# A change to a kernel

A Trainium2 kernel in raw Bass for eight cores. Each change is traced through the code before it is run; then its result is given, and at the end why.

## The inputs

From the reference program:

~~~python
kernel_name = 'mk_prb_d1_jaxref_1024_5067e7'
def setup_inputs(seed: int = 0):
    np.random.seed(seed)
    _w = jnp.asarray
    def _L0_attn_setup():
        import jax, jax.numpy as jnp
        import numpy as np
        B, S, D = (4, 2048, 1024)
        H, K = (16, 64)
        EPS = 0.001
        key = jax.random.key(seed)
        ks = jax.random.split(key, 11)
        s = 0.02
        return {'x': jax.random.normal(ks[0], (B, S, D), jnp.float32), 'Wq': jax.random.normal(ks[1], (D, H, K), jnp.float32) * s, 'bq': jnp.zeros((H, K), jnp.float32), 'Wk': jax.random.normal(ks[2], (D, H, K), jnp.float32) * s, 'bk': jnp.zeros((H, K), jnp.float32), 'Wv': jax.random.normal(ks[3], (D, H, K), jnp.float32) * s, 'bv': jnp.zeros((H, K), jnp.float32), 'Wo': jax.random.normal(ks[4], (H, K, D), jnp.float32) * s, 'bo': jnp.zeros((D,), jnp.float32), 'gamma': jnp.ones((D,), jnp.float32), 'beta': jnp.zeros((D,), jnp.float32)}
    _L0_attn_in = _L0_attn_setup()
    def _L0_ffn_setup():
        import jax, jax.numpy as jnp
        import numpy as np
        FF_DIM = 2048
        TOP_K = 2
        key = jax.random.key(seed)
        k1, k2, k3, k4 = jax.random.split(key, 4)
        B, S, D, E, F = (2, 2048, 1024, 8, FF_DIM)
        std = 0.006
        return {'x': jax.random.normal(k1, (B, S, D), dtype=jnp.float32), 'gate_w': jax.random.normal(k2, (D, E), dtype=jnp.float32) * 0.02, 'gate_up_w': jax.random.normal(k3, (E, D, 2 * F), dtype=jnp.float32) * std, 'down_w': jax.random.normal(k4, (E, F, D), dtype=jnp.float32) * std}
    _L0_ffn_in = _L0_ffn_setup()
    _d = {
        "L0_attn_x": _L0_attn_in["x"],
        "L0_attn_Wq": _L0_attn_in["Wq"],
        "L0_attn_bq": _L0_attn_in["bq"],
        "L0_attn_Wk": _L0_attn_in["Wk"],
        "L0_attn_bk": _L0_attn_in["bk"],
        "L0_attn_Wv": _L0_attn_in["Wv"],
        "L0_attn_bv": _L0_attn_in["bv"],
        "L0_attn_Wo": _L0_attn_in["Wo"],
        "L0_attn_bo": _L0_attn_in["bo"],
        "L0_attn_gamma": _L0_attn_in["gamma"],
        "L0_attn_beta": _L0_attn_in["beta"],
        "L0_ffn_gate_w": _L0_ffn_in["gate_w"],
        "L0_ffn_gate_up_w": _L0_ffn_in["gate_up_w"],
        "L0_ffn_down_w": _L0_ffn_in["down_w"],
    }
    _x0 = _d["L0_attn_x"]
    _d["L0_attn_x"] = jax.random.normal(jax.random.fold_in(jax.random.key(seed), 1), (2, 8192, 1024), dtype=_x0.dtype)
    del _x0
    return _d
~~~

## The kernel

This version passes the check below. Parts that the changes do not touch are left out, as marked.

~~~python
import numpy as np
from contextlib import ExitStack
import concourse.bass as bass
import concourse.mybir as mybir
from concourse.bass_utils import run_bass_kernel_spmd
F32 = mybir.dt.float32
BF16 = mybir.dt.bfloat16
I32 = mybir.dt.int32
U8 = mybir.dt.uint8
AF = mybir.ActivationFunctionType
ALU = mybir.AluOpType
AX = mybir.AxisListType
D = 1024
DC = 8
EXPERTS = 8
FF = 2048
FC = 16
EXP_BIAS = -20.0
S = 8192
Q = 2048
NT = S // 128
TQ = Q // 128
NCH = S // 512
OCH = Q // 512
NP = 8
NQB = Q // 512
KC = S // 128
STEPS = NQB * KC
NSTEP = NP * STEPS
BT = 256
NBK = (2 * Q + EXPERTS * (BT - 1)) // BT
NJ = Q // BT
NPIECE = 12
NRING = 12
PAST_END = 65536.0
NPC = 12 * EXPERTS
RC_J, RC_B, RC_P = 0, EXPERTS * NJ, EXPERTS * NJ + NBK * EXPERTS
RC_I = RC_P + NPIECE
RC_N = RC_I + EXPERTS
N_RO = 41
def expert_steps():
    st = []
    for b in range(NBK):
        st.append(("gu", b, 0))
        if b:
            st.append(("dn", b - 1, 0))
        st += [("gu", b, u) for u in range(1, 8)]
    return st + [("dn", NBK - 1, 0)]
def weight_pieces():
    out = []
    for kind, b, u in expert_steps():
        out += [(b, u)] if kind == "gu" else [(b, 8 + j) for j in range(4)]
    return out
# ... lines 54 to 62 left out
    at, done = [], 0
# ... lines 64 to 68 left out
SIDE = side_work()
def gen_a(m, q):
    p, c = m // NCH, m % NCH
    if p == 0:
        return c
    return NCH + (NCH + OCH) * (p - 1) + (2 * c + q if c < OCH else OCH + c)
def chunk_loads(m):
    first = NCH + (m - NCH) % 3
    return (m - first) // 3 + 1
def build_program():
    nc = bass.Bass("TRN2", target_bir_lowering=False)
    d_x = nc.dram_tensor("x", [S, D], F32, kind="ExternalInput").ap()
    d_wq = nc.dram_tensor("wq", [NP, 128, D], F32, kind="ExternalInput").ap()
    d_wk = nc.dram_tensor("wk", [NP, 128, D], F32, kind="ExternalInput").ap()
    d_wv = nc.dram_tensor("wv", [NP, 128, D], F32, kind="ExternalInput").ap()
    d_wo = nc.dram_tensor("wo", [128, DC * D], F32, kind="ExternalInput").ap()
    d_bqr = nc.dram_tensor("bq_r", [128, NP], F32, kind="ExternalInput").ap()
    d_bkr = nc.dram_tensor("bk_r", [128, NP], F32, kind="ExternalInput").ap()
    d_bvr = nc.dram_tensor("bv_r", [NP, 128, 128], F32, kind="ExternalInput").ap()
    d_bo = nc.dram_tensor("bo", [1, D], F32, kind="ExternalInput").ap()
    d_gw = nc.dram_tensor("gatew_r", [128, DC * EXPERTS], F32, kind="ExternalInput").ap()
    d_gam = nc.dram_tensor("gamma_rep", [128, D], F32, kind="ExternalInput").ap()
    d_bet = nc.dram_tensor("beta_rep", [128, D], F32, kind="ExternalInput").ap()
    d_gup = nc.dram_tensor("gate_up", [EXPERTS, 128, 32, DC * 128], F32, kind="ExternalInput").ap()
    d_dwn = nc.dram_tensor("down", [EXPERTS, 128, FC * D], F32, kind="ExternalInput").ap()
    d_tri = nc.dram_tensor("tri", [128, 256], F32, kind="ExternalInput").ap()
    d_rc = nc.dram_tensor("rconst", [128, RC_N], F32, kind="ExternalInput").ap()
    d_idn = nc.dram_tensor("ident", [128, 128], F32, kind="ExternalInput").ap()
    d_one = nc.dram_tensor("ones", [1, 128], F32, kind="ExternalInput").ap()
    d_xnT = nc.dram_tensor("xnT", [NCH, 128, DC * 512], BF16, kind="Internal").ap()
    d_wsc = nc.dram_tensor("wsc", [EXPERTS * 128 * NPIECE, 4 * D], BF16, kind="Internal").ap()
    d_xno = nc.dram_tensor("xno", [Q, D], BF16, kind="Internal").ap()
    d_xs = nc.dram_tensor("xs", [NBK * BT, D], BF16, kind="Internal").ap()
    d_y = nc.dram_tensor("y", [NBK * BT, D], F32, kind="Internal").ap()
    d_out = nc.dram_tensor("out", [Q, D], F32, kind="ExternalOutput").ap()
    with ExitStack() as ctx:
        en = ctx.enter_context
        def sb(name, n, dt, parts=128):
            return en(nc.sbuf_tensor(name, [parts, n], dt))
# ... lines 108 to 123 left out
        rden = sb("rden", 8, F32)
        idxa = sb("idxa", TQ, I32)
        idxb = sb("idxb", TQ, I32)
        wta = sb("wta", TQ, F32)
        wtb = sb("wtb", TQ, F32)
        widx = sb("widx", NBK * NPIECE, I32)
        arena = en(nc.sbuf_tensor("arena", [128, 196928], U8))
        abase = nc.lookup_mls(arena).memorylocations[0].addr
        def at(name, n, dt, off):
            return nc.alloc_sbuf_tensor_at(name, [128, n], dt, offset=abase + off)
# ... lines 134 to 156 left out
        prod = at("prod", TQ * EXPERTS, F32, ro + 6144)
# ... lines 158 to 167 left out
        cmpb = at("cmpb", NBK * EXPERTS, F32, ro + 7424)
        tri = at("tri_s", 256, BF16, ro + 8192)
        rcon = at("rcon", RC_N, F32, ro + 8704)
        zero = at("zero", D, BF16, ro + 10240)
        xown = at("xown", 2 * D, BF16, ro + 12288)
        wob = at("wob", DC * D, BF16, 180544)
        yf = at("yf", 2 * D, F32, 0)
# ... lines 175 to 181 left out
        silb = at("silb", 2 * 512, F32, 65856)
        yst = at("yst", 2 * D, F32, 69952)
        ring = at("ring", NRING * 4 * D, BF16, 82240)
        base = at("base", 2 * D, F32, 0)
        yga = at("yga", 2 * D, F32, 8192)
        ygb = at("ygb", 2 * D, F32, 16384)
        psA = en(nc.psum_tensor("psA", [128, 2048], F32))
        psB = en(nc.psum_tensor("psB", [128, 1024], F32))
        psK = en(nc.psum_tensor("psK", [128, 512], F32))
        psV = en(nc.psum_tensor("psV", [128, 512], F32))
        def sem(name):
            return en(nc.semaphore(name))
# ... lines 194 to 205 left out
        d_ow = [sem("d_ow%d" % i) for i in range(2)]
        d_xb = [sem("d_xb%d" % i) for i in range(3)]
        d_w = [sem("d_w%d" % i) for i in range(NRING)]
        d_yw = [sem("d_yw%d" % i) for i in range(2)]
        d_ga = [sem("d_ga%d" % i) for i in range(2)]
        d_gb = [sem("d_gb%d" % i) for i in range(2)]
        d_ba = [sem("d_ba%d" % i) for i in range(2)]
        d_fo = [sem("d_fo%d" % i) for i in range(2)]
        t_tr = sem("t_tr")
        t_k = sem("t_k")
        t_v = sem("t_v")
# ... lines 217 to 236 left out
        a_y = sem("a_y")
# ... lines 238 to 247 left out
        v_ro = sem("v_ro")
# ... lines 249 to 255 left out
        v_out = sem("v_out")
        v_hid = sem("v_hid")
        v_y0 = sem("v_y0")
        v_c1 = sem("v_c1")
        v_cmb = sem("v_cmb")
        acc = [psB[:, 0:512], psB[:, 512:1024], psK[:], psV[:]]
        def xslot(n):
            return xst[:, (n % 12) * D:(n % 12 + 1) * D]
        def xn_tile(n):
            return ctxb[:, n * D:(n + 1) * D] if n < TQ else xnb[:, (n % 3) * D:(n % 3 + 1) * D]
        def chunk(m):
            return xnT[:, (m % 3) * DC * 512:(m % 3 + 1) * DC * 512]
        def chunk3(m):
            return chunk(m).rearrange("p (c n) -> p c n", c=DC)
        def weights(p, which):
            o = ((p % 2) * 3 + which) * D
            return wqkv[:, o:o + D]
        def v_chunk(p, c):
            return vx[p % 2][:].rearrange("p (k h o) -> p k h o", k=KC, h=2)[:, 4 * c:4 * c + 4, :, 0:64]
        def wo_out(t, half):
            if t % 2 == 0:
                return psB[:, half * 512:(half + 1) * 512]
            return (psK if half == 0 else psV)[:]
        def prog_sync(E):
            def load_tile(n):
                if n >= 12:
                    E.wait_ge(a_nm, n - 11)
                E.dma_start(out=xslot(n), in_=d_x[n * 128:(n + 1) * 128, :]).then_inc(d_xl[n % 12], 16)
            def store_chunk(c):
                E.wait_ge(a_ev, 4 * c + 4)
                E.dma_start(out=d_xnT[c], in_=chunk(c)).then_inc(d_st[c % 3], 16)
# ... lines 287 to 292 left out
            for m in range(NCH, NP * NCH):
# ... lines 294 to 296 left out
                if m - 3 < NCH:
                    E.wait_ge(d_st[m % 3], 16 * ((m - 3) // 3 + 1))
                    if m - 3 < OCH:
                        E.wait_ge(t_q, m - 2)
                E.wait_ge(t_k, gen_a(m - 3, 1 if (m - 3) % NCH < OCH and m - 3 >= NCH else 0) + 1)
                E.wait_ge(t_v, m - 2)
                E.dma_start(out=chunk(m), in_=d_xnT[c]).then_inc(d_xt[m % 3], 16)
# ... lines 304 to 314 left out
            def load_block(b):
                E.dma_start_transpose(
                    out=xtb[:, (b % 3) * DC * BT:(b % 3 + 1) * DC * BT].rearrange("p (c n) -> p c n", c=DC),
                    in_=d_xs[b * BT:(b + 1) * BT, :]).then_inc(d_xb[b % 3], 16)
            def store_block(b):
                E.wait_ge(v_y0, b + 1)
                E.dma_start(out=d_y[b * BT:b * BT + 128, :], in_=yst[:, 0:D]).then_inc(d_yw[0], 16)
                E.wait_ge(a_y, b + 1)
                E.dma_start(out=d_y[b * BT + 128:(b + 1) * BT, :], in_=yst[:, D:2 * D]).then_inc(d_yw[1], 16)
            for b in range(NBK):
                if b >= 3:
                    E.wait_ge(t_gu, 8 * (b - 2))
                load_block(b)
                if b >= 2:
                    store_block(b - 2)
            store_block(NBK - 2)
            for i in range(2):
                E.wait_ge(d_ow[i], 16 * TQ // 2)
            for t in range(2):
                E.dma_start(out=base[:, t * D:(t + 1) * D], in_=d_out[t * 128:(t + 1) * 128, :]).then_inc(d_ba[t], 16)
            store_block(NBK - 1)
            for t in range(2, TQ):
                E.wait_ge(d_fo[t % 2], 16 * (t // 2))
                E.dma_start(out=base[:, (t % 2) * D:(t % 2 + 1) * D],
                            in_=d_out[t * 128:(t + 1) * 128, :]).then_inc(d_ba[t % 2], 16)
            for i in range(2):
                E.wait_ge(d_yw[i], 16 * NBK)
                E.wait_ge(d_ga[i], 16 * TQ // 2)
                E.wait_ge(d_gb[i], 16 * TQ // 2)
                E.wait_ge(d_ba[i], 16 * TQ // 2)
                E.wait_ge(d_fo[i], 16 * TQ // 2)
        def prog_gpsimd(E):
            def load_weights(p):
                for i, src in enumerate((d_wq, d_wk, d_wv)):
                    E.dma_start(out=weights(p, i), in_=src[p]).then_inc(d_w0[p % 2], 16)
                E.dma_start(out=bvr[:, (p % 2) * 128:(p % 2 + 1) * 128], in_=d_bvr[p]).then_inc(d_w0[p % 2], 16)
# ... lines 351 to 357 left out
            E.dma_start(out=tri[:], in_=d_tri).then_inc(d_pre, 16)
            E.dma_start(out=rcon[:], in_=d_rc).then_inc(d_pre, 16)
            load_weights(1)
            E.wait_ge(a_nm, TQ)
# ... lines 362 to 365 left out
            E.dma_start(out=d_xs.rearrange("(p n) d -> p n d", p=128),
                        in_=zero[:].unsqueeze(1).to_broadcast([128, NBK * BT // 128, D])).then_inc(d_z, 16)
            E.wait_ge(v_ro, N_RO)
            E.wait_ge(d_xn, 16)
            E.wait_ge(d_z, 16)
            for t in range(TQ):
# ... lines 372 to 376 left out
                for idx in (idxa, idxb):
                    E.indirect_dma_start(
                        out=d_xs, out_offset=bass.IndirectOffsetOnAxis(ap=idx[:, t:t + 1], axis=0),
                        in_=xo, in_offset=None).then_inc(d_sx[t % 2], 16)
            k = 0
            for p in range(NP - 1):
                if p + 2 < NP:
                    E.wait_ge(t_k, gen_a(NCH * p + NCH - 1, 0) + 1)
# ... lines 385 to 406 left out
            def load_piece(i):
                b, pc = pieces[i]
                if i >= NRING:
                    ob, op = pieces[i - NRING]
                    if op < 8:
                        E.wait_ge(t_gu, 8 * ob + op + 1)
                    else:
                        E.wait_ge(t_dp, 4 * ob + op - 8 + 1)
                sl = i % NRING
                E.indirect_dma_start(
                    out=ring[:, sl * 4 * D:(sl + 1) * 4 * D], out_offset=None, in_=d_wsc,
                    in_offset=bass.IndirectOffsetOnAxis(ap=widx[:, b * NPIECE + pc:b * NPIECE + pc + 1], axis=0),
                    bounds_check=last_row, oob_is_err=False).then_inc(d_w[sl], 16)
            for i in range(4):
                E.wait_ge(d_pc[i], 16 * NPC // 4)
# ... lines 422 to 430 left out
            def add_beta(t):
                E.wait_ge(d_o[t % 2], 16 * (t // 2 + 1))
                if t >= 2:
                    E.wait_ge(d_ow[t % 2], 16 * (t // 2))
                E.tensor_tensor(out=outst[:, (t % 2) * D:(t % 2 + 1) * D], in0=xre[:, (t % 2) * D:(t % 2 + 1) * D],
                                in1=betr[:], op=ALU.add).then_inc(g_xb, 1)
            add_beta(0)
            add_beta(1)
            for t in range(TQ):
                E.wait_ge(v_out, t + 1)
                E.dma_start(out=d_out[t * 128:(t + 1) * 128, :],
                            in_=outst[:, (t % 2) * D:(t % 2 + 1) * D]).then_inc(d_ow[t % 2], 16)
                if t + 2 < TQ:
                    add_beta(t + 2)
            for i in range(NRING, len(pieces)):
                load_piece(i)
            for i in range(2):
                E.wait_ge(d_yw[i], 16 * NBK)
            for t in range(TQ):
                if t >= 2:
                    E.wait_ge(v_cmb, t - 1)
                for idx, dst, landed in ((idxa, yga, d_ga), (idxb, ygb, d_gb)):
                    E.indirect_dma_start(
                        out=dst[:, (t % 2) * D:(t % 2 + 1) * D], out_offset=None, in_=d_y,
                        in_offset=bass.IndirectOffsetOnAxis(ap=idx[:, t:t + 1], axis=0)).then_inc(landed[t % 2], 16)
        def prog_tensor(E):
            def transpose_tile(n):
                E.wait_ge(a_nm, n + 1)
                if n >= 2:
                    E.wait_ge(a_ev, n - 1)
                o = (n % 2) * 1024
                for c in range(DC):
                    mm = E.matmul(psA[:, o + c * 128:o + (c + 1) * 128], xn_tile(n)[:, c * 128:(c + 1) * 128], idn[:],
                                  start=(c % 4 == 0), stop=(c % 4 == 3))
                mm.then_inc(t_tr, 1)
            def k_part(p, m, c):
                return E.matmul(psK[:], weights(p, 1)[:, c * 128:(c + 1) * 128], chunk3(m)[:, c, :],
                                start=(c == 0), stop=(c == DC - 1))
            def q_part(p, m, c, ps):
                return E.matmul(ps, weights(p, 0)[:, c * 128:(c + 1) * 128], chunk3(m)[:, c, :],
                                start=(c == 0), stop=(c == DC - 1))
            def v_part(p, m, j, c):
                return E.matmul(psV[:, j * 128:(j + 1) * 128], chunk3(m)[:, c, j * 128:(j + 1) * 128],
                                weights(p, 2)[:, c * 128:(c + 1) * 128],
                                start=(j == 0 and c == 0), stop=(j == 3 and c == DC - 1))
            def first_k(m):
                E.wait_ge(a_ev, 4 * m + 4)
                if m:
                    E.wait_ge(v_k, m)
                for c in range(DC):
                    mm = k_part(0, m, c)
                mm.then_inc(t_k, 1)
            def first_v(m):
                if m:
                    E.wait_ge(v_v, m)
                for j in range(4):
                    for c in range(DC):
                        mm = v_part(0, m, j, c)
                mm.then_inc(t_v, 1)
# ... lines 490 to 606 left out
            def project_out(t):
                E.wait_ge(a_ct, t + 1)
                if t >= 2:
                    E.wait_ge(v_y, t - 1)
                for half in range(2):
                    for c in range(DC):
                        E.matmul(wo_out(t, half), ctxt[:, (t % 2) * D + c * 128:(t % 2) * D + (c + 1) * 128],
                                 wob[:, c * D + half * 512:c * D + half * 512 + 512], start=(c == 0), stop=False)
                    mm = E.matmul(wo_out(t, half), onesb[:], bob[0:1, half * 512:half * 512 + 512],
                                  start=False, stop=True)
                mm.then_inc(t_wo, 1)
# ... lines 618 to 663 left out
        def prog_scalar(E):
            def chunk_rstd(c):
                E.wait_ge(v_ag, 4 * c + 4)
                var = mv[:].rearrange("p (n o) -> p n o", o=2)[:, 4 * c:4 * c + 4, 1]
                E.activation(lnt[:, 4 * c:4 * c + 4], var, AF.Ln, bias=constv[:, 0:1]).then_inc(a_ln, 1)
                E.wait_ge(a_ln, c + 1)
                E.activation(rstd[:, 4 * c:4 * c + 4], lnt[:, 4 * c:4 * c + 4], AF.Exp, scale=-0.5).then_inc(a_rs, 1)
            def normalise(n):
                if n % 4 == 0:
                    E.wait_ge(v_nr, n // 4 + 1)
                if n - 3 >= TQ:
                    E.wait_ge(t_tr, n - 2)
                E.activation(xn_tile(n), xslot(n), AF.Identity, bias=nmr[:, n:n + 1],
                             scale=rstd[:, n:n + 1]).then_inc(a_nm, 1)
            def evacuate_tile(n):
                m = n // 4
                E.wait_ge(t_tr, n + 1)
                if n % 4 == 0 and m >= 3:
                    E.wait_ge(d_st[m % 3], 16 * (m // 3))
                    E.wait_ge(t_k, m - 2)
                    E.wait_ge(t_v, m - 2)
                    E.wait_ge(t_lg, min(m - 2, OCH))
                E.activation(chunk3(m)[:, :, (n % 4) * 128:(n % 4 + 1) * 128],
                             psA[:, (n % 2) * 1024:(n % 2 + 1) * 1024].rearrange("p (c n) -> p c n", c=DC),
                             AF.Copy).then_inc(a_ev, 1)
# ... lines 689 to 700 left out
            for g in range(NSTEP):
                E.wait_ge(t_s, g + 1)
                E.activation(pt[:, (g % 4) * 1024:(g % 4 + 1) * 1024], psA[:, (g % 2) * 1024:(g % 2 + 1) * 1024],
                             AF.Exp, bias=EXP_BIAS, scale=0.125).then_inc(a_exp, 1)
            def evacuate_ctx(t):
                E.wait_ge(t_ct, t + 1)
                if t >= 2:
                    E.wait_ge(t_wo, t - 1)
                else:
                    E.wait_ge(t_pv, NSTEP)
                E.activation(ctxt[:, (t % 2) * D:(t % 2 + 1) * D], psA[:, (t % 2) * 1024:(t % 2 + 1) * 1024],
                             AF.Copy).then_inc(a_ct, 1)
            def normalise_own(t):
                E.wait_ge(d_o[t % 2], 16 * (t // 2 + 1))
                if t >= 2:
                    E.wait_ge(v_out, t - 1)
                E.activation(yf[:, (t % 2) * D:(t % 2 + 1) * D], xre[:, (t % 2) * D:(t % 2 + 1) * D], AF.Identity,
                             bias=nmr[:, t:t + 1], scale=rstd[:, t:t + 1]).then_inc(a_xf, 1)
            def second_rstd(t):
                i = t % 2
                E.wait_ge(v_ag2, t + 1)
                E.activation(lnt2[:, i:i + 1], mv2[:, 2 * i + 1:2 * i + 2], AF.Ln,
                             bias=constv[:, 1:2]).then_inc(a_ln2, 1)
                E.wait_ge(a_ln2, t + 1)
                E.activation(rstd2[:, i:i + 1], lnt2[:, i:i + 1], AF.Exp, scale=-0.5).then_inc(a_rs2, 1)
            evacuate_ctx(0)
            normalise_own(0)
# ... lines 728 to 735 left out
            for kind, b, u in expert_steps():
# ... lines 737 to 742 left out
                                 psA[:, (n % 2) * 1024:(n % 2) * 1024 + 512], AF.Silu).then_inc(a_sil, 1)
                else:
                    E.wait_ge(t_dp, 4 * (b + 1))
                    if b:
                        E.wait_ge(d_yw[1], 16 * b)
                    E.activation(yst[:, D:D + 512], acc[2], AF.Copy)
                    E.activation(yst[:, D + 512:2 * D], acc[3], AF.Copy).then_inc(a_y, 1)
            for t in range(TQ):
                E.wait_ge(v_cmb, t + 1)
                E.dma_start(out=d_out[t * 128:(t + 1) * 128, :],
                            in_=base[:, (t % 2) * D:(t % 2 + 1) * D]).then_inc(d_fo[t % 2], 16)
        def prog_vector(E):
            def tile_stats(n):
                E.wait_ge(d_xl[n % 12], 16 * (n // 12 + 1))
                so = (n % 2) * 12
                E.bn_stats(stats[:, so:so + 6], xslot(n)[:, 0:512])
                E.bn_stats(stats[:, so + 6:so + 12], xslot(n)[:, 512:1024]).then_inc(v_bn, 1)
            def tile_moments(n):
                so = (n % 2) * 12
                E.wait_ge(v_bn, n + 1)
                E.bn_aggr(mv[:, 2 * n:2 * n + 2], stats[:, so:so + 12]).then_inc(v_ag, 1)
            def evacuate_k(m):
                p, c = m // NCH, m % NCH
                E.wait_ge(t_k, gen_a(m, 0) + 1)
                E.tensor_scalar(out=kt[p % 2][:, c * 512:(c + 1) * 512], in0=psK[:], scalar1=bkr[:, p:p + 1],
                                scalar2=None, op0=ALU.add).then_inc(v_k, 1)
            def evacuate_q(m):
                p, c = m // NCH, m % NCH
                E.wait_ge(t_k, gen_a(m, 1) + 1)
                E.tensor_scalar(out=qt_[p % 2][:, c * 512:(c + 1) * 512], in0=psK[:], scalar1=bqr[:, p:p + 1],
                                scalar2=None, op0=ALU.add).then_inc(v_k, 1)
            def evacuate_first_q(c):
                E.wait_ge(t_q, c + 1)
                E.tensor_scalar(out=qt_[0][:, c * 512:(c + 1) * 512], in0=psB[:, 512:1024], scalar1=bqr[:, 0:1],
                                scalar2=None, op0=ALU.add).then_inc(v_q, 1)
            def evacuate_v(m):
                p, c = m // NCH, m % NCH
                E.wait_ge(t_v, m + 1)
                E.tensor_tensor(out=v_chunk(p, c), in0=psV[:].rearrange("p (j h o) -> p j h o", j=4, h=2),
                                in1=bvr[:, (p % 2) * 128:(p % 2 + 1) * 128].rearrange("p (h o) -> p h o", h=2)
                                .unsqueeze(1).to_broadcast([128, 4, 2, 64]), op=ALU.add).then_inc(v_v, 1)
            def by_token(t):
                return t[:].rearrange("p (t e) -> p t e", e=EXPERTS)
            def per_token(t):
                return t[:].unsqueeze(2).to_broadcast([128, TQ, EXPERTS])
            def route_logits():
                E.wait_ge(t_lg, OCH)
                lg = psB[:, 0:128].rearrange("p (t e) -> p t e", e=EXPERTS)
                E.tensor_reduce(pmax[:], lg, AX.X, ALU.max).then_inc(v_ro, 1)
                E.wait_ge(v_ro, 1)
                E.tensor_tensor(out=by_token(lgm), in0=lg, in1=per_token(pmax), op=ALU.subtract).then_inc(v_lg, 1)
            def route_choose():
                n = 1
                numbers = rcon[:, RC_I:RC_N].unsqueeze(1).to_broadcast([128, TQ, EXPERTS])
                E.wait_ge(a_rx, 1)
                for k in range(2):
                    src = el if k == 0 else rest
                    chosen = mask if k == 0 else sel
                    E.tensor_reduce(pmax[:], by_token(src), AX.X, ALU.max).then_inc(v_ro, 1)
                    n += 1
                    E.wait_ge(v_ro, n)
                    E.tensor_tensor(out=by_token(prod), in0=by_token(src), in1=per_token(pmax),
                                    op=ALU.is_equal).then_inc(v_ro, 1)
                    n += 1
                    E.wait_ge(v_ro, n)
                    E.scalar_tensor_tensor(out=by_token(prod), in0=by_token(prod), scalar=-100.0, in1=numbers,
                                           op0=ALU.mult, op1=ALU.add).then_inc(v_ro, 1)
                    n += 1
                    E.wait_ge(v_ro, n)
                    E.tensor_reduce(psm[:], by_token(prod), AX.X, ALU.min).then_inc(v_ro, 1)
                    n += 1
                    E.wait_ge(v_ro, n)
                    E.tensor_tensor(out=by_token(chosen), in0=by_token(prod), in1=per_token(psm),
                                    op=ALU.is_equal).then_inc(v_ro, 1)
                    n += 1
                    E.wait_ge(v_ro, n)
                    if k == 0:
                        E.scalar_tensor_tensor(out=rest[:], in0=mask[:], scalar=-4.0, in1=el[:],
                                               op0=ALU.mult, op1=ALU.add).then_inc(v_ro, 1)
                        n += 1
                        E.wait_ge(v_ro, n)
                E.tensor_add(mask[:], mask[:], sel[:]).then_inc(v_ro, 1)
                n += 1
                E.wait_ge(v_ro, n)
                E.tensor_copy(maskb[:], mask[:]).then_inc(v_mk, 1)
                E.tensor_mul(routw[:], mask[:], el[:]).then_inc(v_ro, 1)
                n += 1
                E.wait_ge(v_ro, n)
                E.tensor_reduce(psm[:], by_token(routw), AX.X, ALU.add).then_inc(v_ro, 1)
                n += 1
                E.wait_ge(v_ro, n)
                E.reciprocal(psm[:], psm[:]).then_inc(v_ro, 1)
                n += 1
                E.wait_ge(v_ro, n)
                E.tensor_tensor(out=by_token(routw), in0=by_token(routw), in1=per_token(psm),
                                op=ALU.mult).then_inc(v_ro, 1)
                n += 1
                return n
            def route_slots(n):
# ... lines 842 to 887 left out
                E.tensor_tensor(out=by_token(posm), in0=by_token(rank),
                                in1=boff[:].unsqueeze(1).to_broadcast([128, TQ, EXPERTS]),
                                op=ALU.add).then_inc(v_ro, 1)
                n += 1
                E.wait_ge(v_ro, n)
# ... lines 893 to 897 left out
                E.scalar_tensor_tensor(out=ebs[:, 1:NBK], in0=same[:, 1:NBK], scalar=PAST_END, in1=eb[:, 1:NBK],
                                       op0=ALU.mult, op1=ALU.add).then_inc(v_ro, 1)
                n += 1
                E.wait_ge(v_ro, n)
                E.tensor_tensor(out=widx[:].rearrange("p (b s) -> p b s", s=NPIECE),
                                in0=ebs[:].unsqueeze(2).to_broadcast([128, NBK, NPIECE]),
                                in1=rcon[:, RC_P:RC_I].unsqueeze(1).to_broadcast([128, NBK, NPIECE]),
                                op=ALU.add).then_inc(v_ro, 1)
                n += 1
                E.wait_ge(v_ro, n)
# ... lines 908 to 911 left out
                E.tensor_reduce(pmax[:], by_token(posm), AX.X, ALU.max)
                E.tensor_reduce(psm[:], by_token(posm), AX.X, ALU.add).then_inc(v_ro, 1)
                n += 1
                E.wait_ge(v_ro, n)
# ... lines 916 to 921 left out
                E.tensor_scalar(out=idxb[:], in0=psm[:], scalar1=-1.0, scalar2=None, op0=ALU.add)
                E.tensor_mul(prod[:], prod[:], routw[:]).then_inc(v_ro, 1)
                n += 1
                E.wait_ge(v_ro, n)
                E.tensor_reduce(wta[:], by_token(prod), AX.X, ALU.add).then_inc(v_ro, 1)
                n += 1
                E.wait_ge(v_ro, n)
                E.tensor_sub(prod[:], routw[:], prod[:]).then_inc(v_ro, 1)
                n += 1
                E.wait_ge(v_ro, n)
                E.tensor_reduce(wtb[:], by_token(prod), AX.X, ALU.add).then_inc(v_ro, 1)
                assert n + 1 == N_RO
            E.memset(constv[:, 0:1], 1e-5)
            E.memset(constv[:, 1:2], 1e-3).then_inc(v_cst, 1)
            E.memset(zero[:], 0.0).then_inc(v_cst, 1)
            E.memset(vx[0][:].rearrange("p (k o) -> p k o", o=65)[:, :, 64:65], 1.0)
            E.wait_ge(d_pre, 128)
            n_ro = 0
            for c in range(NCH + 3):
# ... lines 941 to 955 left out
                if c < NCH:
                    E.wait_ge(a_rs, c + 1)
                    mean = mv[:].rearrange("p (n o) -> p n o", o=2)[:, 4 * c:4 * c + 4, 0]
                    E.scalar_tensor_tensor(out=nmr[:, 4 * c:4 * c + 4], in0=mean, scalar=-1.0,
                                           in1=rstd[:, 4 * c:4 * c + 4], op0=ALU.mult, op1=ALU.mult).then_inc(v_nr, 1)
                if c == 6:
                    route_logits()
                elif c == 8:
                    n_ro = route_choose()
# ... lines 965 to 968 left out
            def finish_block(n):
                p, qb = n // NQB, n % NQB
                co = (n % 2) * 520
                E.wait_ge(t_pv, KC * (n + 1))
                E.tensor_copy(cx[:, co:co + 260], psB[:, 0:260])
                E.tensor_copy(cx[:, co + 260:co + 520], psB[:, 512:772]).then_inc(v_cx, 1)
                E.wait_ge(v_cx, n + 1)
                cx3 = cx[:, co:co + 520].rearrange("p (i o) -> p i o", o=65)
                E.reciprocal(rden[:], cx3[:, :, 64]).then_inc(v_rd, 1)
                E.wait_ge(v_rd, n + 1)
                if n == 0:
                    E.wait_ge(d_xn, 16)
                for hh in range(2):
                    dst = ctxb[:].rearrange("p (t n) -> p t n", t=TQ)[:, 4 * qb:4 * qb + 4,
                                                                      p * 128 + hh * 64:p * 128 + hh * 64 + 64]
                    op = E.tensor_tensor(out=dst, in0=cx3[:, 4 * hh:4 * hh + 4, 0:64],
                                         in1=rden[:, 4 * hh:4 * hh + 4].unsqueeze(2).to_broadcast([128, 4, 64]),
                                         op=ALU.mult)
                op.then_inc(v_ct, 1)
# ... lines 988 to 997 left out
                        elif kind == "v" and i == (3, 1):
                            evacuate_v(m)
            finish_block(NP * NQB - 1)
            E.wait_ge(d_wo_, 48)
            for t in range(TQ):
                i = t % 2
                y = yf[:, i * D:(i + 1) * D]
# ... lines 1005 to 1017 left out
                E.scalar_tensor_tensor(out=y, in0=y, scalar=mv2[:, 2 * i:2 * i + 1], in1=gamr[:],
                                       op0=ALU.subtract, op1=ALU.mult).then_inc(v_gm, 1)
                E.wait_ge(v_gm, t + 1)
                E.wait_ge(a_rs2, t + 1)
                E.wait_ge(g_xb, t + 1)
                E.scalar_tensor_tensor(out=o, in0=y, scalar=rstd2[:, i:i + 1], in1=o,
                                       op0=ALU.mult, op1=ALU.add).then_inc(v_out, 1)
            for kind, b, u in expert_steps():
                if kind == "gu":
# ... lines 1027 to 1030 left out
                                 psA[:, (n % 2) * 1024 + 512:(n % 2) * 1024 + 1024]).then_inc(v_hid, 1)
                else:
                    E.wait_ge(t_dp, 4 * (b + 1))
                    if b:
                        E.wait_ge(d_yw[0], 16 * b)
                    E.tensor_copy(yst[:, 0:512], acc[0])
                    E.tensor_copy(yst[:, 512:D], acc[1]).then_inc(v_y0, 1)
            for t in range(TQ):
                sl = slice((t % 2) * D, (t % 2 + 1) * D)
                E.wait_ge(d_ba[t % 2], 16 * (t // 2 + 1))
                E.wait_ge(d_ga[t % 2], 16 * (t // 2 + 1))
                E.scalar_tensor_tensor(out=base[:, sl], in0=yga[:, sl], scalar=wta[:, t:t + 1], in1=base[:, sl],
                                       op0=ALU.mult, op1=ALU.add).then_inc(v_c1, 1)
                E.wait_ge(d_gb[t % 2], 16 * (t // 2 + 1))
                E.wait_ge(v_c1, t + 1)
                E.scalar_tensor_tensor(out=base[:, sl], in0=ygb[:, sl], scalar=wtb[:, t:t + 1], in1=base[:, sl],
                                       op0=ALU.mult, op1=ALU.add).then_inc(v_cmb, 1)
        with nc.Block() as block:
            block.sync(prog_sync)
            block.tensor(prog_tensor)
# ... lines 1051 to 1054 left out
def make_in_maps(n_cores, L0_attn_x, Wq, bq, Wk, bk, Wv, bv, Wo, bo,
                 gamma, beta, gate_w, gate_up_w, down_w):
    f32 = np.float32
    X = np.asarray(L0_attn_x, f32)
    def rows(w):
        return np.ascontiguousarray(np.asarray(w, f32).reshape(DC, 128, D).transpose(1, 0, 2).reshape(128, DC * D))
    def by_pair(w):
        return np.ascontiguousarray(np.asarray(w, f32).reshape(DC, 128, NP, 128)
                                    .transpose(2, 1, 0, 3).reshape(NP, 128, D))
# ... lines 1064 to 1083 left out
    rconst = np.zeros((128, RC_N), f32)
    rconst[:, RC_J:RC_B] = np.tile(np.arange(NJ) * BT, EXPERTS)
    rconst[:, RC_B:RC_P] = np.repeat(np.arange(NBK), EXPERTS)
    rconst[:, RC_P:RC_I] = np.arange(128)[:, None] * NPIECE + np.arange(NPIECE)[None, :]
    rconst[:, RC_I:] = np.arange(EXPERTS)
    n_q = X.shape[1] // Q
    in_maps = []
    for c in range(n_cores):
# ... lines 1092 to 1115 left out
~~~

## The check

Each version is built for the chip and then run in the instruction-level simulator with its race detector on. The run must end, and the outputs must be finite and agree with the reference within bounds. A version can fail by a data race, a semaphore race, a deadlock, NaN or inf, wrong values, a read of memory that it has not written, or a refusal by the build. The simulator fills memory that was never written with NaN and refuses most reads of bytes that still belong to an earlier tile.

## Change 1, to the kernel above

~~~diff
--- before.py
+++ after.py
@@ -33,10 +33,12 @@
 NPIECE = 12
 NRING = 12
 PAST_END = 65536.0
+PAST_ROW = 65536.0
 NPC = 12 * EXPERTS
 RC_J, RC_B, RC_P = 0, EXPERTS * NJ, EXPERTS * NJ + NBK * EXPERTS
 RC_I = RC_P + NPIECE
-RC_N = RC_I + EXPERTS
+RC_T = RC_I + EXPERTS
+RC_N = RC_T + TQ
 N_RO = 41
 def expert_steps():
     st = []
@@ -99,7 +101,7 @@
     d_wsc = nc.dram_tensor("wsc", [EXPERTS * 128 * NPIECE, 4 * D], BF16, kind="Internal").ap()
     d_xno = nc.dram_tensor("xno", [Q, D], BF16, kind="Internal").ap()
     d_xs = nc.dram_tensor("xs", [NBK * BT, D], BF16, kind="Internal").ap()
-    d_y = nc.dram_tensor("y", [NBK * BT, D], F32, kind="Internal").ap()
+    d_slot = nc.dram_tensor("slot", [NBK * BT, 2], F32, kind="Internal").ap()
     d_out = nc.dram_tensor("out", [Q, D], F32, kind="ExternalOutput").ap()
     with ExitStack() as ctx:
         en = ctx.enter_context
@@ -124,9 +126,9 @@
         rden = sb("rden", 8, F32)
         idxa = sb("idxa", TQ, I32)
         idxb = sb("idxb", TQ, I32)
-        wta = sb("wta", TQ, F32)
-        wtb = sb("wtb", TQ, F32)
         widx = sb("widx", NBK * NPIECE, I32)
+        slots = sb("slots", 4 * NBK, F32)
+        slot_row = sb("slot_row", 2 * NBK, I32)
         arena = en(nc.sbuf_tensor("arena", [128, 196928], U8))
         abase = nc.lookup_mls(arena).memorylocations[0].addr
         def at(name, n, dt, off):
@@ -168,6 +170,7 @@
         cmpb = at("cmpb", NBK * EXPERTS, F32, ro + 7424)
         tri = at("tri_s", 256, BF16, ro + 8192)
         rcon = at("rcon", RC_N, F32, ro + 8704)
+        chosen = at("chosen", 4 * TQ, F32, 172608)[:].rearrange("p (k t o) -> p k t o", k=2, t=TQ)
         zero = at("zero", D, BF16, ro + 10240)
         xown = at("xown", 2 * D, BF16, ro + 12288)
         wob = at("wob", DC * D, BF16, 180544)
@@ -182,9 +185,7 @@
         silb = at("silb", 2 * 512, F32, 65856)
         yst = at("yst", 2 * D, F32, 69952)
         ring = at("ring", NRING * 4 * D, BF16, 82240)
-        base = at("base", 2 * D, F32, 0)
-        yga = at("yga", 2 * D, F32, 8192)
-        ygb = at("ygb", 2 * D, F32, 16384)
+        slots3 = slots[:].rearrange("p (b o) -> p b o", o=2)
         psA = en(nc.psum_tensor("psA", [128, 2048], F32))
         psB = en(nc.psum_tensor("psB", [128, 1024], F32))
         psK = en(nc.psum_tensor("psK", [128, 512], F32))
@@ -207,10 +208,9 @@
         d_xb = [sem("d_xb%d" % i) for i in range(3)]
         d_w = [sem("d_w%d" % i) for i in range(NRING)]
         d_yw = [sem("d_yw%d" % i) for i in range(2)]
-        d_ga = [sem("d_ga%d" % i) for i in range(2)]
-        d_gb = [sem("d_gb%d" % i) for i in range(2)]
-        d_ba = [sem("d_ba%d" % i) for i in range(2)]
-        d_fo = [sem("d_fo%d" % i) for i in range(2)]
+        d_si = sem("d_si")
+        d_sw = sem("d_sw")
+        d_sl = sem("d_sl")
         t_tr = sem("t_tr")
         t_k = sem("t_k")
         t_v = sem("t_v")
@@ -256,8 +256,8 @@
         v_out = sem("v_out")
         v_hid = sem("v_hid")
         v_y0 = sem("v_y0")
-        v_c1 = sem("v_c1")
-        v_cmb = sem("v_cmb")
+        v_tk = sem("v_tk")
+        v_sr = sem("v_sr")
         acc = [psB[:, 0:512], psB[:, 512:1024], psK[:], psV[:]]
         def xslot(n):
             return xst[:, (n % 12) * D:(n % 12 + 1) * D]
@@ -316,33 +316,12 @@
                 E.dma_start_transpose(
                     out=xtb[:, (b % 3) * DC * BT:(b % 3 + 1) * DC * BT].rearrange("p (c n) -> p c n", c=DC),
                     in_=d_xs[b * BT:(b + 1) * BT, :]).then_inc(d_xb[b % 3], 16)
-            def store_block(b):
-                E.wait_ge(v_y0, b + 1)
-                E.dma_start(out=d_y[b * BT:b * BT + 128, :], in_=yst[:, 0:D]).then_inc(d_yw[0], 16)
-                E.wait_ge(a_y, b + 1)
-                E.dma_start(out=d_y[b * BT + 128:(b + 1) * BT, :], in_=yst[:, D:2 * D]).then_inc(d_yw[1], 16)
             for b in range(NBK):
                 if b >= 3:
                     E.wait_ge(t_gu, 8 * (b - 2))
                 load_block(b)
-                if b >= 2:
-                    store_block(b - 2)
-            store_block(NBK - 2)
-            for i in range(2):
-                E.wait_ge(d_ow[i], 16 * TQ // 2)
-            for t in range(2):
-                E.dma_start(out=base[:, t * D:(t + 1) * D], in_=d_out[t * 128:(t + 1) * 128, :]).then_inc(d_ba[t], 16)
-            store_block(NBK - 1)
-            for t in range(2, TQ):
-                E.wait_ge(d_fo[t % 2], 16 * (t // 2))
-                E.dma_start(out=base[:, (t % 2) * D:(t % 2 + 1) * D],
-                            in_=d_out[t * 128:(t + 1) * 128, :]).then_inc(d_ba[t % 2], 16)
             for i in range(2):
                 E.wait_ge(d_yw[i], 16 * NBK)
-                E.wait_ge(d_ga[i], 16 * TQ // 2)
-                E.wait_ge(d_gb[i], 16 * TQ // 2)
-                E.wait_ge(d_ba[i], 16 * TQ // 2)
-                E.wait_ge(d_fo[i], 16 * TQ // 2)
         def prog_gpsimd(E):
             def load_weights(p):
                 for i, src in enumerate((d_wq, d_wk, d_wv)):
@@ -378,6 +357,16 @@
                     E.indirect_dma_start(
                         out=d_xs, out_offset=bass.IndirectOffsetOnAxis(ap=idx[:, t:t + 1], axis=0),
                         in_=xo, in_offset=None).then_inc(d_sx[t % 2], 16)
+            E.wait_ge(v_tk, 3)
+            E.dma_start(out=d_slot.rearrange("(p n) o -> p (n o)", p=128), in_=slots[:]).then_inc(d_si, 16)
+            E.wait_ge(d_si, 16)
+            for t in range(TQ):
+                for k, idx in enumerate((idxa, idxb)):
+                    E.indirect_dma_start(
+                        out=d_slot, out_offset=bass.IndirectOffsetOnAxis(ap=idx[:, t:t + 1], axis=0),
+                        in_=chosen[:, k, t, :], in_offset=None).then_inc(d_sw, 16)
+            E.wait_ge(d_sw, 16 * 2 * TQ)
+            E.dma_start(out=slots3, in_=d_slot.rearrange("(b p) o -> p b o", p=128)).then_inc(d_sl, 16)
             k = 0
             for p in range(NP - 1):
                 if p + 2 < NP:
@@ -442,17 +431,28 @@
                             in_=outst[:, (t % 2) * D:(t % 2 + 1) * D]).then_inc(d_ow[t % 2], 16)
                 if t + 2 < TQ:
                     add_beta(t + 2)
+            last_token = E.to_reg(Q - 1)
+            def add_block(b):
+                E.wait_ge(v_y0, b + 1)
+                E.wait_ge(a_y, b + 1)
+                for i in range(2):
+                    if b:
+                        E.wait_ge(d_yw[i], 16 * b)
+                for i in range(2):
+                    E.indirect_dma_start(
+                        out=d_out, out_offset=bass.IndirectOffsetOnAxis(ap=slot_row[:, 2 * b + i:2 * b + i + 1], axis=0),
+                        in_=yst[:, i * D:(i + 1) * D], in_offset=None, compute_op=ALU.add,
+                        bounds_check=last_token, oob_is_err=False).then_inc(d_yw[i], 16)
+            E.wait_ge(v_sr, 1)
+            for i in range(2):
+                E.wait_ge(d_ow[i], 16 * TQ // 2)
             for i in range(NRING, len(pieces)):
+                b, pc = pieces[i]
+                if pc == 4 and b >= 2:
+                    add_block(b - 2)
                 load_piece(i)
-            for i in range(2):
-                E.wait_ge(d_yw[i], 16 * NBK)
-            for t in range(TQ):
-                if t >= 2:
-                    E.wait_ge(v_cmb, t - 1)
-                for idx, dst, landed in ((idxa, yga, d_ga), (idxb, ygb, d_gb)):
-                    E.indirect_dma_start(
-                        out=dst[:, (t % 2) * D:(t % 2 + 1) * D], out_offset=None, in_=d_y,
-                        in_offset=bass.IndirectOffsetOnAxis(ap=idx[:, t:t + 1], axis=0)).then_inc(landed[t % 2], 16)
+            add_block(NBK - 2)
+            add_block(NBK - 1)
         def prog_tensor(E):
             def transpose_tile(n):
                 E.wait_ge(a_nm, n + 1)
@@ -743,14 +743,12 @@
                                  psA[:, (n % 2) * 1024:(n % 2) * 1024 + 512], AF.Silu).then_inc(a_sil, 1)
                 else:
                     E.wait_ge(t_dp, 4 * (b + 1))
+                    E.wait_ge(d_sl, 16)
                     if b:
                         E.wait_ge(d_yw[1], 16 * b)
-                    E.activation(yst[:, D:D + 512], acc[2], AF.Copy)
-                    E.activation(yst[:, D + 512:2 * D], acc[3], AF.Copy).then_inc(a_y, 1)
-            for t in range(TQ):
-                E.wait_ge(v_cmb, t + 1)
-                E.dma_start(out=d_out[t * 128:(t + 1) * 128, :],
-                            in_=base[:, (t % 2) * D:(t % 2 + 1) * D]).then_inc(d_fo[t % 2], 16)
+                    w = slots3[:, 2 * b + 1, 1:2]
+                    E.activation(yst[:, D:D + 512], acc[2], AF.Copy, scale=w)
+                    E.activation(yst[:, D + 512:2 * D], acc[3], AF.Copy, scale=w).then_inc(a_y, 1)
         def prog_vector(E):
             def tile_stats(n):
                 E.wait_ge(d_xl[n % 12], 16 * (n // 12 + 1))
@@ -791,9 +789,12 @@
                 E.tensor_reduce(pmax[:], lg, AX.X, ALU.max).then_inc(v_ro, 1)
                 E.wait_ge(v_ro, 1)
                 E.tensor_tensor(out=by_token(lgm), in0=lg, in1=per_token(pmax), op=ALU.subtract).then_inc(v_lg, 1)
+            def token_rows():
+                for k in range(2):
+                    E.tensor_copy(chosen[:, k, :, 0], rcon[:, RC_T:RC_N]).then_inc(v_tk, 1)
             def route_choose():
                 n = 1
-                numbers = rcon[:, RC_I:RC_N].unsqueeze(1).to_broadcast([128, TQ, EXPERTS])
+                numbers = rcon[:, RC_I:RC_T].unsqueeze(1).to_broadcast([128, TQ, EXPERTS])
                 E.wait_ge(a_rx, 1)
                 for k in range(2):
                     src = el if k == 0 else rest
@@ -923,17 +924,19 @@
                 E.tensor_mul(prod[:], prod[:], routw[:]).then_inc(v_ro, 1)
                 n += 1
                 E.wait_ge(v_ro, n)
-                E.tensor_reduce(wta[:], by_token(prod), AX.X, ALU.add).then_inc(v_ro, 1)
+                E.tensor_reduce(chosen[:, 0, :, 1], by_token(prod), AX.X, ALU.add).then_inc(v_ro, 1)
                 n += 1
                 E.wait_ge(v_ro, n)
                 E.tensor_sub(prod[:], routw[:], prod[:]).then_inc(v_ro, 1)
                 n += 1
                 E.wait_ge(v_ro, n)
-                E.tensor_reduce(wtb[:], by_token(prod), AX.X, ALU.add).then_inc(v_ro, 1)
+                E.tensor_reduce(chosen[:, 1, :, 1], by_token(prod), AX.X, ALU.add).then_inc(v_ro, 1)
                 assert n + 1 == N_RO
             E.memset(constv[:, 0:1], 1e-5)
             E.memset(constv[:, 1:2], 1e-3).then_inc(v_cst, 1)
             E.memset(zero[:], 0.0).then_inc(v_cst, 1)
+            E.memset(slots3[:, :, 1:2], 0.0)
+            E.memset(slots3[:, :, 0:1], PAST_ROW).then_inc(v_tk, 1)
             E.memset(vx[0][:].rearrange("p (k o) -> p k o", o=65)[:, :, 64:65], 1.0)
             E.wait_ge(d_pre, 128)
             n_ro = 0
@@ -958,7 +961,9 @@
                     mean = mv[:].rearrange("p (n o) -> p n o", o=2)[:, 4 * c:4 * c + 4, 0]
                     E.scalar_tensor_tensor(out=nmr[:, 4 * c:4 * c + 4], in0=mean, scalar=-1.0,
                                            in1=rstd[:, 4 * c:4 * c + 4], op0=ALU.mult, op1=ALU.mult).then_inc(v_nr, 1)
-                if c == 6:
+                if c == 5:
+                    token_rows()
+                elif c == 6:
                     route_logits()
                 elif c == 8:
                     n_ro = route_choose()
@@ -998,6 +1003,8 @@
                         elif kind == "v" and i == (3, 1):
                             evacuate_v(m)
             finish_block(NP * NQB - 1)
+            E.wait_ge(d_sl, 16)
+            E.tensor_copy(slot_row[:], slots3[:, :, 0]).then_inc(v_sr, 1)
             E.wait_ge(d_wo_, 48)
             for t in range(TQ):
                 i = t % 2
@@ -1031,20 +1038,13 @@
                                  psA[:, (n % 2) * 1024 + 512:(n % 2) * 1024 + 1024]).then_inc(v_hid, 1)
                 else:
                     E.wait_ge(t_dp, 4 * (b + 1))
+                    E.wait_ge(d_sl, 16)
                     if b:
                         E.wait_ge(d_yw[0], 16 * b)
-                    E.tensor_copy(yst[:, 0:512], acc[0])
-                    E.tensor_copy(yst[:, 512:D], acc[1]).then_inc(v_y0, 1)
-            for t in range(TQ):
-                sl = slice((t % 2) * D, (t % 2 + 1) * D)
-                E.wait_ge(d_ba[t % 2], 16 * (t // 2 + 1))
-                E.wait_ge(d_ga[t % 2], 16 * (t // 2 + 1))
-                E.scalar_tensor_tensor(out=base[:, sl], in0=yga[:, sl], scalar=wta[:, t:t + 1], in1=base[:, sl],
-                                       op0=ALU.mult, op1=ALU.add).then_inc(v_c1, 1)
-                E.wait_ge(d_gb[t % 2], 16 * (t // 2 + 1))
-                E.wait_ge(v_c1, t + 1)
-                E.scalar_tensor_tensor(out=base[:, sl], in0=ygb[:, sl], scalar=wtb[:, t:t + 1], in1=base[:, sl],
-                                       op0=ALU.mult, op1=ALU.add).then_inc(v_cmb, 1)
+                    w = slots3[:, 2 * b, 1:2]
+                    E.tensor_scalar(out=yst[:, 0:512], in0=acc[0], scalar1=w, scalar2=None, op0=ALU.mult)
+                    E.tensor_scalar(out=yst[:, 512:D], in0=acc[1], scalar1=w, scalar2=None,
+                                    op0=ALU.mult).then_inc(v_y0, 1)
         with nc.Block() as block:
             block.sync(prog_sync)
             block.tensor(prog_tensor)
@@ -1085,7 +1085,8 @@
     rconst[:, RC_J:RC_B] = np.tile(np.arange(NJ) * BT, EXPERTS)
     rconst[:, RC_B:RC_P] = np.repeat(np.arange(NBK), EXPERTS)
     rconst[:, RC_P:RC_I] = np.arange(128)[:, None] * NPIECE + np.arange(NPIECE)[None, :]
-    rconst[:, RC_I:] = np.arange(EXPERTS)
+    rconst[:, RC_I:RC_T] = np.arange(EXPERTS)
+    rconst[:, RC_T:] = np.arange(128)[:, None] + 128 * np.arange(TQ)[None, :]
     n_q = X.shape[1] // Q
     in_maps = []
     for c in range(n_cores):
~~~

### Trace

1. The hunks, in order.
 - Constants: `PAST_ROW`, `RC_T`, and `RC_N` grown by TQ = 16 columns.
 - DRAM: `d_y` is replaced by `d_slot` [NBK*BT, 2] F32.
 - SBUF: `wta`/`wtb` go; `slots` (4*NBK F32) and `slot_row` (2*NBK I32) come; `chosen` is placed at arena byte 172608.
 - `base`, `yga`, `ygb` go; the view `slots3` comes.
 - Semaphores: `d_ga`, `d_gb`, `d_ba`, `d_fo`, `v_c1`, `v_cmb` go; `d_si`, `d_sw`, `d_sl`, `v_tk`, `v_sr` come.
 - SP: block stores and base loads go; only the final `d_yw` wait stays.
 - GpSimd: builds the slot table; `add_block` scatters with add into `d_out`; the gathers go.
 - Scalar and Vector: evacuation into `yst` is scaled by a slot weight; the combine loops go.
 - Vector: `token_rows`, two memsets, weight reductions into `chosen`, the `slot_row` copy. Host: `rconst` columns.

2. Sizes. NBK = (4096 + 2040)//256 = 23, so there are 5888 slots = 46*128. `slots` holds 92 floats per partition, seen as [128, 46, 2]; `slot_row` holds 46. RC_B = 64, RC_P = 248, RC_I = 260, RC_T = 268, RC_N = 284. `rcon` starts at ro+8704 and takes 1136 bytes, ending at ro+9840, below `zero` at ro+10240. SBUF outside the arena grows by 368+184-128 = 424 bytes, which is small; the full total cannot be formed from the printed lines.

3. Does any reader of the old `RC_I:RC_N` range remain? `numbers` now uses `RC_I:RC_T`, the host fills `RC_I:RC_T` with expert numbers, and `RC_T:` holds p + 128t, which is the row used by `d_out[t * 128:(t + 1) * 128, :]`.

4. Is `chosen` free memory? It takes 256 bytes, 172608 to 172864. `ring` runs from 82240 to 180544 and covers it. GpSimd itself writes the ring, and its `load_piece` calls come after `E.wait_ge(d_sw, 16 * 2 * TQ)` on the same queue, so those reads have landed. The attention buffers are in lines left out. `xown` ends at ro+16384, and `wob` starts at 180544; if ro is 156224 the new tile begins exactly where `xown` ends. That value is not printed, so this overlap remains a residual risk.

5. Name clash: `route_choose` assigns a local `chosen = mask if k == 0 else sel`. That shadows only inside that function. `token_rows` and the GpSimd program take the outer name. `route_slots` uses `chosen[:, 0, :, 1]`, and no printed line there assigns it.

6. Slot table writes. Vector does `E.memset(slots3[:, :, 1:2], 0.0)`, then the row memset incrementing `v_tk` to 1, then two copies at c = 5, reaching 3. `rcon` is ready, since `E.wait_ge(d_pre, 128)` precedes the loop. The weights in column 1 come from reductions counted in `v_ro`; the final one makes 41, and GpSimd waited `v_ro >= N_RO` before its first scatter. The first memset carries no increment; it stands before the incrementing one on VectorE, whose queue the Trainium skill calls strict FIFO with a pipe drain between operations. GpSimd also waits `v_ro` 41, which lies much later on Vector. Every byte of `slots` and `chosen` is thus written before its DMA read.

7. Slot table DMAs. The init store is waited through `d_si` 16. Then 32 scatters increment `d_sw`, and the only wait is for all 512, so partial completions cannot satisfy it. Rows are unique, because `idxa` and `idxb` are the positions already used to fill `d_xs`. The readback overwrites `slots` after the init read has landed, and `d_sl` 16 releases the readers. Layout: slot (2b+i)*128 + p lands in `slots3[p, 2b+i]`; `yst` half i, partition p is slot b*256 + i*128 + p. They match. The readback uses 128*46 = 5888 eight-byte runs, a modest descriptor count.

8. Operands. `w` is [128,1] F32, legal as a Vector pointer scalar and as a ScalarE scale operand; `acc` is one PSUM bank each, and only one tensor input comes from PSUM. `slot_row` copies F32 to I32; 65536 is exact. The accumulate is issued from GpSimd, the only queue that may do it, with F32 on both sides. `last_token = 2047` drops 65536. Padding slots also have weight 0 and zero rows of `d_xs`.

9. Can two adds collide on a token? The Trainium skill warns that an accumulating DMA loses additions if another write to the same bytes is in flight, and that duplicate indices in one DMA land only once. Within a block, all 256 slots belong to one expert, and a token's second choice is a different expert, so the two halves name disjoint rows. Repeated indices are only out-of-bounds ones. Between blocks, `add_block(b)` waits both `d_yw[i] >= 16*b`, so block b-1 has fully landed. The plain stores of `d_out` are finished: `E.wait_ge(d_ow[i], 16 * TQ // 2)` asks for 128 on each.

10. Reuse of `yst`. Vector's evacuation b waits `d_yw[0] >= 16b`, Scalar's waits `d_yw[1] >= 16b`, and `add_block(b)` waits `v_y0` and `a_y` >= b+1. b = 0: no prior wait. b = 11: 176. b = 22: 352. SP ends on 368, produced by 23 adds: b-2 for b = 2..22 gives 0..20, then 21 and 22 explicitly.

11. Deadlock between adds and weight loads? Piece positions: (b,0) at 12b-4, (b-1,8..11) at 12b-3..12b, (b,1..7) at 12b+1..12b+7. `add_block(b-2)` is issued just before position 12b+4.
 - b = 2: positions up to 27 must be issued. Position 27 = (2,3) reuses the slot of 15 = (1,3), so it needs `t_gu >= 12`. Evacuation of block 0 has no `d_yw` wait and stands before gu(1,1) in Vector's stream, so PE can reach gu(1,3). Then add 0 is issued. Evacuation of block 1 needs it and the pieces up to position 24, already issued.
 - General: evacuation k waits add k-1, issued before position 12(k+1)+4. Its earlier loads need at most gu(k,3), which needs evacuation k-1, hence add k-2. The chain descends to block 0 and has no cycle.
 - Last: add 21 follows all loads and needs evacuation 21, which needs add 20, issued before (22,4). Evacuation 22 needs add 21, issued before add 22's waits.

12. Early waits: `d_sl` is produced before GpSimd's pair loop and depends on routing in Vector's first phase, so Vector's wait after the last `finish_block` cannot hold its own producer. `v_sr` is signalled before the output loop, while GpSimd waits for it after that loop.

13. Removed waits. SP's `store_block` no longer paces `load_block`; slot reuse there is still guarded by `E.wait_ge(t_gu, 8 * (b - 2))`. The gather buffers and their semaphores vanish together.

14. Weighing. No fault follows from the printed lines. The riskiest new access is the scatter-add into `d_out`, closed by the `d_yw[i] >= 16 * b` waits and the one-expert-per-block layout. Residual risks are the unseen neighbours of byte 172608 and the builder's handling of an indirect add with a bounds check. The forecast is a pass.

Verdict before the run: it passes the check (chance of passing: 82 in 100).

### Result

The version passed the check. It also gave the right result on a Trainium2 chip.

## Why change 1 passed

A near version read memory that it had not written, or went out of bounds:

~~~text
RuntimeError: Attempt to read data for sbuf tensor slots (id: 26) accessed memory that's potentially conflicting with
  - slot_w_98 (line 190, 
~~~

From that version to this one (the hunks that bear on the fault; 6 others are left out):

~~~diff
--- before.py
+++ after.py
@@ -128,5 +128,6 @@
         idxb = sb("idxb", TQ, I32)
         widx = sb("widx", NBK * NPIECE, I32)
-        slots = sb("slots", 4 * NBK, I32)
+        slots = sb("slots", 4 * NBK, F32)
+        slot_row = sb("slot_row", 2 * NBK, I32)
         arena = en(nc.sbuf_tensor("arena", [128, 196928], U8))
         abase = nc.lookup_mls(arena).memorylocations[0].addr
@@ -186,8 +186,5 @@
         yst = at("yst", 2 * D, F32, 69952)
         ring = at("ring", NRING * 4 * D, BF16, 82240)
-        sbase = nc.lookup_mls(slots).memorylocations[0].addr
-        slot_row = slots[:].rearrange("p (b o) -> p b o", o=2)
-        slot_w = nc.alloc_sbuf_tensor_at("slot_w", [128, 4 * NBK], F32, offset=sbase)[:].rearrange(
-            "p (b o) -> p b o", o=2)
+        slots3 = slots[:].rearrange("p (b o) -> p b o", o=2)
         psA = en(nc.psum_tensor("psA", [128, 2048], F32))
         psB = en(nc.psum_tensor("psB", [128, 1024], F32))
@@ -443,8 +441,8 @@
                 for i in range(2):
                     E.indirect_dma_start(
-                        out=d_out, out_offset=bass.IndirectOffsetOnAxis(ap=slot_row[:, 2 * b + i, 0:1], axis=0),
+                        out=d_out, out_offset=bass.IndirectOffsetOnAxis(ap=slot_row[:, 2 * b + i:2 * b + i + 1], axis=0),
                         in_=yst[:, i * D:(i + 1) * D], in_offset=None, compute_op=ALU.add,
                         bounds_check=last_token, oob_is_err=False).then_inc(d_yw[i], 16)
-            E.wait_ge(d_sl, 16)
+            E.wait_ge(v_sr, 1)
             for i in range(2):
                 E.wait_ge(d_ow[i], 16 * TQ // 2)
@@ -749,5 +747,5 @@
                     if b:
                         E.wait_ge(d_yw[1], 16 * b)
-                    w = slot_w[:, 2 * b + 1, 1:2]
+                    w = slots3[:, 2 * b + 1, 1:2]
                     E.activation(yst[:, D:D + 512], acc[2], AF.Copy, scale=w)
                     E.activation(yst[:, D + 512:2 * D], acc[3], AF.Copy, scale=w).then_inc(a_y, 1)
@@ -933,11 +931,11 @@
                 n += 1
                 E.wait_ge(v_ro, n)
-                E.tensor_reduce(chosen_w[:, 1, :, 1], by_token(prod), AX.X, ALU.add).then_inc(v_ro, 1)
+                E.tensor_reduce(chosen[:, 1, :, 1], by_token(prod), AX.X, ALU.add).then_inc(v_ro, 1)
                 assert n + 1 == N_RO
             E.memset(constv[:, 0:1], 1e-5)
             E.memset(constv[:, 1:2], 1e-3).then_inc(v_cst, 1)
             E.memset(zero[:], 0.0).then_inc(v_cst, 1)
-            E.memset(slot_w[:, :, 1:2], 0.0)
-            E.memset(slot_row[:, :, 0:1], PAST_ROW).then_inc(v_tk, 1)
+            E.memset(slots3[:, :, 1:2], 0.0)
+            E.memset(slots3[:, :, 0:1], PAST_ROW).then_inc(v_tk, 1)
             E.memset(vx[0][:].rearrange("p (k o) -> p k o", o=65)[:, :, 64:65], 1.0)
             E.wait_ge(d_pre, 128)
@@ -1006,4 +1004,6 @@
                             evacuate_v(m)
             finish_block(NP * NQB - 1)
+            E.wait_ge(d_sl, 16)
+            E.tensor_copy(slot_row[:], slots3[:, :, 0]).then_inc(v_sr, 1)
             E.wait_ge(d_wo_, 48)
             for t in range(TQ):
@@ -1042,5 +1042,5 @@
                     if b:
                         E.wait_ge(d_yw[0], 16 * b)
-                    w = slot_w[:, 2 * b, 1:2]
+                    w = slots3[:, 2 * b, 1:2]
                     E.tensor_scalar(out=yst[:, 0:512], in0=acc[0], scalar1=w, scalar2=None, op0=ALU.mult)
                     E.tensor_scalar(out=yst[:, 512:D], in0=acc[1], scalar1=w, scalar2=None,
~~~

The easiest place to break was the slot record, which holds two kinds of value: a token row, used as an integer scatter index, and a weight, used as a float.

The near version kept both types in one set of bytes. It had `slots = sb("slots", 4 * NBK, I32)` and a second tensor `slot_w` made by `alloc_sbuf_tensor_at(... offset=sbase)` on the same address. Weights were zeroed through `slot_w` and rows through `slots`. The message says a read of `slots` met memory potentially conflicting with `slot_w`. The read is likely the store `in_=slots[:]` into `d_slot`; the printed text stops before naming it. The rule, that bytes under one tensor's name must not be read under another while still belonging to it, comes from the message and the check's description.

Here `slots` is F32 throughout, and `slots3 = slots[:].rearrange(...)` is a view of that same tensor. The index is a real conversion into its own memory: `E.tensor_copy(slot_row[:], slots3[:, :, 0]).then_inc(v_sr, 1)`, and GpSimd holds `E.wait_ge(v_sr, 1)` before `add_block`. Rows up to 2047 and the filler 65536 are exact in fp32.

The other risk, lost additions, which the Trainium skill's DMA page warns of, is closed between blocks by `E.wait_ge(d_yw[i], 16 * b)`. The two adds of one block may be in flight together, and they are safe because a block's slots belong to one expert, so they name different rows.

The trace in hindsight. The forecast was right. Steps 9 to 11 carried the verdict: adds one block at a time, 23 increments of 16 making 368, and the ring order that leaves add 0 reachable before position 28. The near version's actual danger, one set of bytes under two tensor names, was only touched: step 1 calls `slots3` a view and step 8 notes the F32 to I32 copy, without saying why that copy exists. Step 4 (neighbours of byte 172608), step 9 (one expert per block) and step 12 (where routing runs) rested partly on left-out lines. The pass shows no conflict at 172608 in that run, and that the bounded indirect add builds; the right result on the chip supports the add there too.

To carry over. When a change packs integers and floats into one record, check that every write and read of those bytes goes through the same tensor, and that an integer index stored there as a float is converted to an integer, with a wait before its reader.
